# A change to a kernel

A Trainium2 kernel in raw Bass. Each change is traced through the code before it is run; then its result is given, and at the end why.

## The inputs

From the reference program:

~~~python
kernel_name = 'mk_macaron_d1_jaxref_r2_1cf9a4'
~~~

The reference program's inputs, by name, type and shape:

~~~text
L0_attn_x: float32 [4, 2048, 512]
L0_attn_ln_w: float32 [512]
L0_attn_ln_b: float32 [512]
L0_attn_W_in: float32 [2048, 512]
L0_attn_W_conv: float32 [1024, 4]
L0_attn_b_conv: float32 [1024]
L0_attn_W_xproj: float32 [64, 1024]
L0_attn_W_dt: float32 [1024, 32]
L0_attn_b_dt: float32 [1024]
L0_attn_A_log: float32 [1024, 16]
L0_attn_D_skip: float32 [1024]
L0_attn_W_out: float32 [512, 1024]
L0_ffn_W_r: float32 [512, 512]
L0_ffn_W_k: float32 [512, 512]
L0_ffn_W_v: float32 [512, 512]
L0_ffn_mu_r: float32 [512]
L0_ffn_mu_k: float32 [512]
~~~

## The kernel

This version passes the check below. Parts that the changes do not touch are left out, as marked.

~~~python
from contextlib import ExitStack
import concourse.bass as bass
from concourse import mybir
ALU = mybir.AluOpType
ACT = mybir.ActivationFunctionType
F32 = mybir.dt.float32
I32 = mybir.dt.int32
P = 128
T = 128
SEG = T + 1
EPS = 1e-5
RSQRT_GUESS = 1597463007.0
NEWTON = 3
class Marks:
    def __init__(self, sem, names):
        self.sem, self.names = sem, names.split() if isinstance(names, str) else names
        assert len(set(self.names)) == len(self.names)
    def at(self, chunk, name):
        return chunk * len(self.names) + (self.names.index(name) + 1)
def due(value):
    return not isinstance(value, int) or value > 0
def build(nc, x, mu_r, mu_k, w_r, w_k, w_v, ln_w, ln_b, w_in, w_conv, b_conv, w_x, w_dt, b_dt,
          a_log, d_skip, w_out, out):
    BATCHES, L, D = x.shape
    E, NS = a_log.shape
    R = w_dt.shape[0]
    KC = w_conv.shape[1]
    B = 2
    PAIRS = BATCHES // B
    NCH = L // T * PAIRS
    W = B * T
    CT, ET = D // P, E // P
    HT = ET // 2
    TB = W // P
    NSTEP = 2 * NS
# ... lines 36 to 47 stand in the diff
            return ctx.enter_context(nc.sbuf_tensor(name, shape, dt))
        def ps(name, shape):
# ... lines 50 to 56 stand in the diff
        win_sb = sb("win_sb", [P, CT, 2 * E])
        wx_sb = sb("wx_sb", [P, ET, XR])
        wdt_sb = sb("wdt_sb", [P, E])
        wout_sb = sb("wout_sb", [P, ET, D])
        ident = sb("ident", [P, P])
        vec = sb("vec", [P, 6, CT])
        conv_sb = sb("conv_sb", [P, ET, KC])
        evec = sb("evec", [P, 4, ET])
        neg_a = sb("neg_a", [P, ET, NS])
# ... lines 66 to 71 left out
        ffn_mix = [sb(f"ffn_mix{i}", [P, CT, W]) for i in range(2)]
        ffn_last = [sb(f"ffn_last{i}", [P, PAIRS, CT, B]) for i in range(2)]
        stats = [sb(f"stats{i}", [P, TB, 6]) for i in range(3)]
        mv = [sb(f"mv{i}", [P, TB, 2]) for i in range(3)]
        nv = [sb(f"nv{i}", [P, 2 * TB]) for i in range(3)]
        shift = [sb(f"shift{i}", [P, TB]) for i in range(2)]
        nt = [sb(f"nt{i}", [P, 2 * TB]) for i in range(3)]
        rs = [sb(f"rs{i}", [P, 2 * TB]) for i in range(3)]
        xn_col = sb("xn_col", [P, PAIRS, CT, W])
        xs_pad = sb("xs_pad", [P, 2, 2, B, T + KC - 1])
        xs_last = sb("xs_last", [P, PAIRS, ET, B, KC - 1])
# ... lines 83 to 112 stand in the diff
                       "pr0 pr1 pr2 pr3 rel0 sq0 rel1 sq1 th0 th1") for i in range(2)]
        f_dve = [Marks(sem(f"ffn{i}_dve"), "st0 st1 mv0 mv1 xk0 xk1 xk2 xk3 xr0 xr1 xr2 xr3 g0 g1"
                       + " o0 o1" * (i == 0)) for i in range(2)]
        f_pool = [Marks(sem(f"ffn{i}_pool"), ["v"] + newton + ["mean", "shift"] + ["o"] * (i == 1))
                  for i in range(2)]
        m_pe = Marks(sem("mamba_pe"), "T0 T1 xs0 xs1 xs2 xs3 xp")
        m_act = Marks(sem("mamba_act"), "xn0 xn1 xn2 xn3 raw0 lead0 last0 tapa0 tapb0 "
                      "raw1 lead1 last1 tapa1 tapb1 th0 th1 raw2 lead2 last2 tapa2 tapb2 "
                      "raw3 lead3 last3 tapa3 tapb3 th2 th3 xp")
        taps = [f"c{q}{c}" for q in range(KC - 1) for c in "ab"]
        m_dve = Marks(sem("mamba_dve"), ["st0", "st1", "mv0", "mv1", "in0", "in1", "ln0", "ln1"] + [
# ... lines 124 to 157 stand in the diff
            return mm[:, NUMBER[group] % BANKS, :]
        def bank_free(it, group):
            n = NUMBER[group] - BANKS
            while True:
                if n < 0:
                    n, it = n + SLOTS, it - 1
                if n < len(GROUPS):
                    _, off, marks, name = GROUPS[n]
                    if not isinstance(it, int) or 0 <= it + off < NCH:
                        return marks.sem, marks.at(it + off, name)
                if it < -2:
                    return None
                n -= BANKS
# ... lines 171 to 191 left out
        def _(sp):
            def rows_of(dram, k, pair, tb):
                return dram[B * pair + tb, bass.ds((k - pair) * (T // PAIRS), T), :]
            def load_x(k, pair):
                if due(count := m_pool.at(k - 1, "res")):
                    sp.wait_ge(m_pool.sem, count)
                    sp.sem_inc(passed_sp, 1)
                if due(count := m_dve.at(k - 1, "ln1")):
                    sp.wait_ge(m_dve.sem, count)
                    sp.sem_inc(passed_sp, 1)
                for tb in range(TB):
                    sp.dma_start(xin[:, tb, :], rows_of(x, k, pair, tb)).then_inc(x_loaded, 16)
            for i, v in ((0, mu_r), (1, mu_k), (4, ln_w), (5, ln_b)):
                sp.dma_start(vec[:, i, :], v).then_inc(v_loaded, 16)
            for i, v in ((0, b_conv), (1, b_dt), (2, d_skip)):
                sp.dma_start(evec[:, i, :], v).then_inc(v_loaded, 16)
            sp.dma_start(conv_sb[:, :, :], w_conv.rearrange("(t p) k -> p t k", p=P)).then_inc(v_loaded, 16)
            sp.dma_start(neg_a[:, :, :], a_log.rearrange("(t p) n -> p t n", p=P)).then_inc(v_loaded, 16)
            load_x(0, 0)
            for dst, src, loaded in ((wk_sb, w_k, wk_loaded), (wr_sb, w_r, wr_loaded),
                                     (wv_sb, w_v, wv_loaded), (win_sb, w_in, win_loaded),
                                     (wx_sb, w_x, wx_loaded)):
                sp.dma_start(dst[:, :, :], src.rearrange("(t p) n -> p t n", p=P)).then_inc(loaded, 16)
# ... lines 215 to 232 stand in the diff
                    sp.sem_inc(passed_sp, 1)
# ... lines 234 to 253 stand in the diff
        def _(pe):
            pe.wait_ge(init_pool, 3)
            def first(it):
                return isinstance(it, int) and it < 2
            def turn_rows(it, group, src, marks):
                for j in range(2):
                    if free := bank_free(it, group + f"T{j}"):
                        pe.wait_ge(*free)
                    o = bank(group + f"T{j}").rearrange("p (c w) -> p c w", c=2)
                    for c in range(2):
                        for tb in range(TB):
                            ct = 2 * j + c
                            last = pe.transpose(o[:, c, tb * P:(tb + 1) * P],
                                                src[:, tb, ct * P:(ct + 1) * P], ident[:, :])
                    last.then_inc(marks.sem, 1)
            def ffn_turn(it, i, k):
                pe.wait_ge(f_act[i].sem, f_act[i].at(k, "ln1"))
                turn_rows(it, f"f{i}", ffn_row[i], f_pe[i])
            def ffn_r(it, i, k, tb):
                pe.wait_ge(f_dve[i].sem, f_dve[i].at(k, "xr3"))
                if free := bank_free(it, f"f{i}r{tb}"):
                    pe.wait_ge(*free)
                if first(it):
                    pe.wait_ge(wr_loaded, 16)
                for ct in range(CT):
                    last = pe.matmul(bank(f"f{i}r{tb}"), mix(i, 0)[:, ct, tb * P:(tb + 1) * P],
                                     wr_sb[:, ct, :], start=ct == 0, stop=ct == CT - 1)
                last.then_inc(f_pe[i].sem, 1)
            def ffn_k(it, i, k, j):
                pe.wait_ge(f_dve[i].sem, f_dve[i].at(k, "xk3"))
                if free := bank_free(it, f"f{i}k{j}"):
                    pe.wait_ge(*free)
# ... lines 286 to 288 left out
                for c in range(2):
                    dt = 2 * j + c
                    for ct in range(CT):
                        last = pe.matmul(o[:, c, :], wk_sb[:, ct, dt * P:(dt + 1) * P],
                                         mix(i, 1)[:, ct, :], start=ct == 0, stop=ct == CT - 1)
                last.then_inc(f_pe[i].sem, 1)
            def ffn_v(it, i, k, tb):
                pe.wait_ge(f_act[i].sem, f_act[i].at(k, "sq1"))
                if free := bank_free(it, f"f{i}v{tb}"):
                    pe.wait_ge(*free)
                if first(it):
                    pe.wait_ge(wv_loaded, 16)
                for ct in range(CT):
                    last = pe.matmul(bank(f"f{i}v{tb}"), ffn_col[i][:, ct, tb * P:(tb + 1) * P],
                                     wv_sb[:, ct, :], start=ct == 0, stop=ct == CT - 1)
                last.then_inc(f_pe[i].sem, 1)
# ... lines 305 to 307 left out
            def project(it, group, e0, marks, pair):
                if free := bank_free(it, group):
                    pe.wait_ge(*free)
# ... lines 311 to 313 left out
                for c in range(2):
                    for ct in range(CT):
                        last = pe.matmul(o[:, c, :], win_sb[:, ct, e0 + c * P:e0 + (c + 1) * P],
                                         xn_col[:, pair, ct, :], start=ct == 0, stop=ct == CT - 1)
                last.then_inc(marks.sem, 1)
            def xs(it, k, j, pair):
                pe.wait_ge(m_act.sem, m_act.at(k, "xn3"))
# ... lines 321 to 323 left out
            def xproj(it, k, part):
                pe.wait_ge(m_dve.sem, m_dve.at(k, f"silu{2 * part + 1}"))
                if part == 0:
                    if free := bank_free(it, "xp"):
                        pe.wait_ge(*free)
                if first(it):
                    pe.wait_ge(wx_loaded, 16)
                for et in range(HT * part, HT * part + HT):
                    last = pe.matmul(bank("xp")[0:XR, 0:W], wx_sb[:, et, :], xc2[:, et, :],
# ... lines 333 to 346 stand in the diff
                    pe.wait_ge(*free)
                if first(it):
                    pe.wait_ge(wdt_loaded, 16)
                o = bank(f"dt{hf}_{j}").rearrange("p (c w) -> p c w", c=2)
                for c in range(2):
                    et = HT * hf + 2 * j + c
# ... lines 353 to 370 stand in the diff
                for c in range(2):
# ... lines 372 to 378 stand in the diff
                    pe.wait_ge(y_dve.sem, y_dve.at(k, "g3"))
                    if free := bank_free(it, f"o{tb}"):
                        pe.wait_ge(*free)
                if first(it):
                    pe.wait_ge(wout_loaded, 16)
                gated, half = ((u[:, 1, :, :], 1), (ffn_col[1], 0))[part]
                for e in range(HT):
                    last = pe.matmul(bank(f"o{tb}"), gated[:, e, tb * P:(tb + 1) * P],
                                     wout_sb[:, HT * half + e, :], start=part == 0 and e == 0,
# ... lines 388 to 415 stand in the diff
                        if s in (2, 3):
                            ffn_k(it, 0, f, s - 2)
                        if s in (4, 5):
                            ffn_r(it, 0, f, s - 4)
                    if scan and s in (7, 8):
                        dt_proj(it, it, 1, s - 7)
                    if front and s in (6, 7):
                        ffn_v(it, 0, f, s - 6)
                    if back and 8 <= s < 12:
                        out_proj(it, b, (s - 8) // 2, s % 2)
                    if front and s == 13:
                        mamba_turn(it, f)
                    if scan and s == 13:
# ... lines 429 to 437 stand in the diff
                        xs(it, f, (s - 13) // 2, 1 - pair)
                    if scan and s == 18:
                        z(it, 2, pair)
                    if back and s in (20, 21):
                        ffn_k(it, 1, b, s - 20)
                    if front:
                        if s in (22, 23):
                            xproj(it, f, s - 22)
                    if back and s == 23:
                        ffn_r(it, 1, b, 0)
                    if front and s == 24:
                        dt_proj(it, f, 0, 0)
                        dt_proj(it, f, 0, 1)
                    if back:
                        if s == 26:
# ... lines 453 to 467 stand in the diff
            act.wait_ge(v_loaded, 16 * 9)
            act.activation(neg_a[:, :, :], neg_a[:, :, :], ACT.Exp).then_inc(init_act, 1)
            act.wait_ge(init_act, 1)
            act.activation(neg_a[:, :, :], neg_a[:, :, :], ACT.Copy, scale=-1.0).then_inc(init_act, 1)
# ... lines 472 to 474 left out
            def ffn_norm(i, k, scanned=True):
# ... lines 476 to 485 left out
                for tb in range(TB):
                    act.activation(ffn_row[i][:, tb, :], (xin, xout)[i][:, tb, :], ACT.Identity,
                                   scale=rs[i][:, tb:tb + 1],
                                   bias=shift[i][:, tb:tb + 1]).then_inc(f_act[i].sem, 1)
            def ffn_columns(i, k, pair):
                if i == 1:
                    act.wait_ge(y_pe.sem, y_pe.at(k, "o1"))
                if due(count := f_pe[i].at(k - 1, "v1")):
                    act.wait_ge(f_pe[i].sem, count)
                for j in range(2):
                    act.wait_ge(f_pe[i].sem, f_pe[i].at(k, f"T{j}"))
                    for_j = ffn_col[i][:, 2 * j:2 * j + 2, :].rearrange("p c (b s) -> p (c b) s", b=B)
                    act.activation(for_j[:, :, 1:SEG],
                                   bank(f"f{i}T{j}").rearrange("p (q t) -> p q t", t=T),
                                   ACT.Copy).then_inc(f_act[i].sem, 1)
                both = ffn_col[i][:, :, :].rearrange("p c (b s) -> p (c b) s", b=B)
                last = ffn_last[i][:, pair, :, :].rearrange("p c b -> p (c b)").unsqueeze(2)
# ... lines 503 to 519 left out
                    act.wait_ge(h_pe.sem, h_pe.at(k + 1 if scanned else k, "sd1_1"))
# ... lines 521 to 551 left out
            def conv_start(k, j, pair):
# ... lines 553 to 561 left out
                act.activation(pad[:, :, KC - 1:], src.rearrange("p (q t) -> p q t", t=T),
                               ACT.Copy).then_inc(m_act.sem, 1)
                if due(count := m_act.at(k - 1, f"last{j}")):
                    act.wait_ge(m_act.sem, count)
                act.activation(pad[:, :, 0:KC - 1], hist, ACT.Copy).then_inc(m_act.sem, 1)
                act.wait_ge(m_act.sem, m_act.at(k, f"lead{j}"))
                act.activation(hist, pad[:, :, T:T + KC - 1], ACT.Copy).then_inc(m_act.sem, 1)
                if due(count := h_pool.at(k - 1, "u1")):
                    act.wait_ge(h_pool.sem, count)
                if due(count := h_act.at(k - 1, "dd1")):
                    act.wait_ge(h_act.sem, count)
                for c in range(2):
                    et = 2 * j + c
                    act.activation(xc2[:, et, :], src[:, c * W:(c + 1) * W], ACT.Identity,
                                   scale=conv_sb[:, et, KC - 1:KC],
                                   bias=evec[:, 0, et:et + 1]).then_inc(m_act.sem, 1)
            def conv_tanh(k, j):
# ... lines 579 to 581 left out
                elif due(count := m_dve.at(k - 1, f"silu{j + 2}")):
                    act.wait_ge(m_dve.sem, count)
                act.activation(ffn_row[0][:, j % 2, :], xc2[:, 2 * j:2 * j + 2, :].rearrange("p c w -> p (c w)"),
                               ACT.Tanh, scale=0.5).then_inc(m_act.sem, 1)
            def x_rows(k):
                act.wait_ge(m_pe.sem, m_pe.at(k, "xp"))
# ... lines 588 to 603 stand in the diff
                        act.wait_ge(decay_done, count)
                act.wait_ge(h_pe.sem, h_pe.at(k, f"dt{hf}_{j}"))
                for e in (2 * j, 2 * j + 1):
                    act.activation(delta[:, hf, e, :], bank(f"dt{hf}_{j}")[:, (e % 2) * W:(e % 2 + 1) * W],
                                   ACT.Identity,
                                   bias=evec[:, 1, HT * hf + e:HT * hf + e + 1]).then_inc(h_act.sem, 1)
            def softplus_exp(k, hf):
                if hf == 0:
                    if due(count := 2 * NSTEP * (k - 1) + NSTEP):
# ... lines 613 to 618 left out
                act.wait_ge(h_act.sem, h_act.at(k, f"xd{hf}"))
                act.activation(soft(hf), delta[:, hf, :, :].rearrange("p e w -> p (e w)"),
                               ACT.Abs).then_inc(h_act.sem, 1)
                act.wait_ge(h_act.sem, h_act.at(k, f"abs{hf}"))
                act.activation(soft(hf), soft(hf), ACT.Exp, scale=-1.0).then_inc(h_act.sem, 1)
            def softplus_ln(k, hf):
                act.wait_ge(h_act.sem, h_act.at(k, f"exp{hf}"))
                act.activation(soft(hf), soft(hf), ACT.Ln, bias=1.0).then_inc(h_act.sem, 1)
            def skip_columns(k, hf, fronted=True):
                if hf == 0:
# ... lines 629 to 631 left out
                    if due(count := h_pe.at(k - 1, "sd1_1")):
                        act.wait_ge(h_pe.sem, count)
                else:
                    if fronted:
                        act.wait_ge(f_pe[0].sem, f_pe[0].at(k + 1, "r1"))
                    act.wait_ge(h_pe.sem, h_pe.at(k, "sd0_1"))
                for e in range(HT):
# ... lines 639 to 649 stand in the diff
                    act.wait_ge(y_dve.sem, count)
                act.activation(gate[:, 2 * j:2 * j + 2, :].rearrange("p c w -> p (c w)"), bank(f"z{j}"),
                               ACT.Tanh, scale=0.5).then_inc(z_act.sem, 1)
            def first_decay(k, hf):
                act.wait_ge(h_pool.sem, h_pool.at(k, f"xa{hf}"))
                c = carry[:, hf, :, :, :].rearrange("p n e b -> p (n e b)")
                act.activation(c, c, ACT.Exp).then_inc(h_act.sem, 1)
            def decays(it, s, j):
                hf, n = divmod(s, NS)
# ... lines 659 to 661 left out
                if due(count := 2 * NSTEP * it + q - DBANKS + 1):
                    act.wait_ge(scan_done, count)
                for e in (2 * j, 2 * j + 1):
                    act.activation(decay[:, q % DBANKS, e % 2, :, 1:T], col3(delta[:, hf, e, :])[:, :, 1:T], ACT.Exp,
                                   scale=neg_a[:, HT * hf + e, n:n + 1]).then_inc(decay_done, 1)
            def save(it, s, pair):
                if due(count := 2 * (NSTEP * it + s + 1)):
                    act.wait_ge(scan_done, count)
                act.activation(state[:, pair, s, :, :], h[:, s % RING, :, :, T - 1], ACT.Copy).then_inc(saved, 1)
            def body(it, pair):
                scan, front, back, ahead = has(it, 0), has(it, 1), has(it, -1), has(it, 2)
                f, b = it + 1, it - 1
                other = (pair + 1) % PAIRS
                for s in range(NSTEP):
                    if scan:
                        decays(it, s, 0)
                        decays(it, s, 1)
                    if s < SAVE:
                        if back:
                            save(b, NSTEP - SAVE + s, other)
                    elif scan:
# ... lines 683 to 691 stand in the diff
                            ffn_before(0, f, 1)
                        if s == 4:
                            ffn_before(0, f, 0)
                    if scan and s == 4:
                        gate_tanh(it, 0)
                    if front:
# ... lines 698 to 701 left out
                    if scan:
# ... lines 703 to 711 left out
                        if s == 13:
                            skip_columns(it, 1, front)
                    if front:
                        if s == 16:
                            mamba_columns(f, other)
                        if s == 17:
                            conv_start(f, 0, other)
                    if scan and s == 16:
# ... lines 720 to 728 stand in the diff
                        ffn_columns(1, b, other)
                    if front and s in (19, 20):
                        conv_tanh(f, s - 19)
                    if back and s == 19:
                        ffn_before(1, b, 1, scan, front)
                    if scan and s == 21:
                        gate_tanh(it, 2)
                    if front and s in (21, 22):
                        conv_start(f, s - 19, other)
# ... lines 738 to 756 left out
                    if back and s == 31:
                        ffn_tanh(1, b, 1)
                    if front:
                        if s == 30:
# ... lines 761 to 767 stand in the diff
        def _(dve):
            dve.memset(decay[:, :, :, :, :], 0.0).then_inc(init_dve, 1)
            dve.wait_ge(v_loaded, 16 * 9)
            dve.tensor_scalar(vec[:, 2:4, :], vec[:, 0:2, :], -1.0, 1.0, ALU.mult,
                              ALU.add).then_inc(init_dve, 1)
            dve.tensor_scalar(evec[:, 3, :], evec[:, 2, :], 0.5, None, ALU.mult).then_inc(init_dve, 1)
            dve.wait_ge(init_dve, 3)
            def norm_stats(q, marks, k, src):
                for tb in range(TB):
                    dve.bn_stats(stats[q][:, tb, :], src[:, tb, :]).then_inc(marks.sem, 1)
                for tb in range(TB):
                    dve.wait_ge(marks.sem, marks.at(k, f"st{tb}"))
                    dve.sem_inc(passed_dve, 1)
                    dve.bn_aggr(mv[q][:, tb, :], stats[q][:, tb, :]).then_inc(marks.sem, 1)
            def normalise(q, pool_marks, marks, k, src, dst, r0):
                dve.wait_ge(pool_marks.sem, pool_marks.at(k, f"y{NEWTON - 1}"))
                for tb in range(TB):
                    dve.tensor_scalar(dst[:, tb, :], src[:, tb, :], mv[q][:, tb, 0:1],
                                      rs[q][:, r0 + tb:r0 + tb + 1], ALU.subtract,
                                      ALU.mult).then_inc(marks.sem, 1)
# ... lines 788 to 791 left out
            def ffn_mix_in(i, k, q):
                for ct in range(CT):
                    dve.wait_ge(f_act[i].sem, f_act[i].at(k, f"{'pr' if q == 0 else 'pk'}{ct}"))
                    m = col3(mix(i, q)[:, ct, :])
                    dve.scalar_tensor_tensor(out=m, in0=fcol(i, ct, 1), scalar=vec[:, q, ct:ct + 1],
                                             in1=m, op0=ALU.mult, op1=ALU.add).then_inc(f_dve[i].sem, 1)
            def ffn_gate(i, k, tb):
                dve.wait_ge(f_pe[i].sem, f_pe[i].at(k, f"v{tb}"))
                dve.wait_ge(f_act[i].sem, f_act[i].at(k, f"th{tb}"))
# ... lines 801 to 818 left out
                            dve.wait_ge(m_act.sem, m_act.at(k, f"tap{'ab'[c]}{j}"))
                        else:
                            dve.wait_ge(m_dve.sem, m_dve.at(k, f"c{q - 1}{'ab'[c]}{j}"))
# ... lines 822 to 830 left out
            def softplus_sum(k, hf):
                dve.wait_ge(h_act.sem, h_act.at(k, f"ln{hf}"))
                d = delta[:, hf, :, :].rearrange("p e w -> p (e w)")
                dve.scalar_tensor_tensor(out=d, in0=d, scalar=0.0,
                                         in1=soft(hf), op0=ALU.max,
                                         op1=ALU.add).then_inc(h_dve.sem, 1)
            def gate_silu(k, j):
                dve.wait_ge(z_act.sem, z_act.at(k, f"{j}"))
                g = gate[:, 2 * j:2 * j + 2, :].rearrange("p c w -> p (c w)")
                dve.scalar_tensor_tensor(out=g, in0=g, scalar=1.0, in1=bank(f"z{j}"), op0=ALU.add,
                                         op1=ALU.mult).then_inc(z_dve.sem, 1)
            def gate_y(k, j):
                dve.wait_ge(y_pe.sem, y_pe.at(k, f"T{j}"))
                dve.wait_ge(z_dve.sem, z_dve.at(k, f"{j}"))
# ... lines 845 to 852 left out
                dve.tensor_tensor(o, gate[:, 2 * j:2 * j + 2, :],
                                  bank(f"YT{j}").rearrange("p (c w) -> p c w", c=2),
                                  ALU.mult).then_inc(y_dve.sem, 1)
            def out_add(k, tb, pair):
                dve.wait_ge(y_pe.sem, y_pe.at(k, f"o{tb}"))
# ... lines 858 to 860 left out
                dve.scalar_tensor_tensor(out=xout[:, tb, :], in0=bank(f"o{tb}"), scalar=0.5,
                                         in1=res[:, pair, tb, :], op0=ALU.mult,
                                         op1=ALU.add).then_inc(y_dve.sem, 1)
            def scan(it, s, j):
                q = 2 * s + j
                if j == 0:
                    if due(count := 2 * NSTEP * it + 2 * s + 2):
                        dve.wait_ge(dbx_done, count)
                if due(count := NEXP * it + 2 * (q + 1)):
                    dve.wait_ge(decay_done, count)
# ... lines 871 to 902 stand in the diff
                    if back and s == 1:
                        gate_silu(b, 3)
                    if front:
                        if s == 2:
                            ffn_mix_in(0, f, 1)
                        if s == 3:
                            ffn_mix_in(0, f, 0)
                    if scn and s == 3:
# ... lines 911 to 917 stand in the diff
                        if s == 9:
                            ffn_gate(0, f, 0)
                        if s == 10:
# ... lines 921 to 923 left out
                            dve.wait_ge(f_dve[0].sem, f_dve[0].at(f, "o1"))
# ... lines 925 to 937 left out
                    if back and s == 14:
                        dve.wait_ge(y_dve.sem, y_dve.at(b, "x1"))
# ... lines 940 to 965 left out
        def _(pool):
# ... lines 967 to 1017 left out
            def ffn_add(k):
                pool.wait_ge(f_dve[1].sem, f_dve[1].at(k, "g1"))
                pool.tensor_tensor(xout[:, :, :], xout[:, :, :], ffn_row[1][:, :, :],
                                   ALU.add).then_inc(f_pool[1].sem, 1)
            def mamba_rstd(k):
# ... lines 1023 to 1025 left out
                pool.sem_inc(passed_pool, 1)
                pool.tensor_scalar(nv[2][:, 0:TB], mv[2][:, :, 1], 1.0, EPS, ALU.mult,
                                   ALU.add).then_inc(m_pool.sem, 1)
                pool.tensor_scalar(nv[2][:, TB:2 * TB], mv[2][:, :, 1], 1.0 + EPS, EPS * EPS, ALU.mult,
                                   ALU.add).then_inc(m_pool.sem, 1)
                rsqrt(2, m_pool, k, 2 * TB)
            def make_res(k, pair):
                pool.wait_ge(m_dve.sem, m_dve.at(k, "ln1"))
                pool.tensor_tensor(res[:, pair, :, :], res[:, pair, :, :], xin[:, :, :], ALU.add).then_inc(m_pool.sem, 1)
            def first_delta(k, hf):
                pool.wait_ge(h_dve.sem, h_dve.at(k, f"delta{hf}"))
                d0 = delta[:, hf, :, :].rearrange("p e (b t) -> p e b t", b=B)[:, :, :, 0]
                pool.tensor_tensor(carry[:, hf, :, :, :],
# ... lines 1039 to 1041 left out
                                   ALU.mult).then_inc(h_pool.sem, 1)
            def first_state(k, hf, pair):
                pool.wait_ge(h_act.sem, h_act.at(k, f"a0{hf}"))
                if due(count := NSTEP * (k - 2) + NS * (hf + 1)):
                    pool.wait_ge(saved, count)
                pool.tensor_tensor(carry[:, hf, :, :, :], carry[:, hf, :, :, :],
                                   state[:, pair, NS * hf:NS * (hf + 1), :, :],
                                   ALU.mult).then_inc(h_pool.sem, 1)
            def make_u(k, hf):
                pool.wait_ge(m_dve.sem, m_dve.at(k, "silu3"))
                if hf == 1:
                    if due(count := y_pe.at(k - 1, "half1")):
                        pool.wait_ge(y_pe.sem, count)
                pool.tensor_tensor(u[:, hf, :, :], delta[:, hf, :, :], xc2[:, HT * hf:HT * (hf + 1), :],
# ... lines 1056 to 1073 stand in the diff
                                   ALU.mult).then_inc(dbx_done, 1)
                pool.wait_ge(dbx_done, 2 * NSTEP * it + 2 * s + 1)
                first = h[:, s % RING, :, :, 0]
                pool.tensor_tensor(first, first, carry[:, hf, n, :, :], ALU.add).then_inc(dbx_done, 1)
            def body(it, pair):
                scn, front, back, ahead = has(it, 0), has(it, 1), has(it, -1), has(it, 2)
                f, b = it + 1, it - 1
                for s in range(NSTEP):
# ... lines 1082 to 1129 left out
~~~

## The check

Each version is built for the chip and then run in the instruction-level simulator with its race detector on. The run must end, and the outputs must be finite and agree with the reference within bounds. A version can fail by a data race, a semaphore race, a deadlock, NaN or inf, wrong values, a read of memory that it has not written, or a refusal by the build. The simulator fills memory that was never written with NaN and refuses most reads of bytes that still belong to an earlier tile.

## Change 1, to the kernel above

~~~diff
--- before.py
+++ after.py
@@ -36,12 +36,11 @@
     XR = R + 2 * NS
     NEXP, NSTT = NSTEP * HT, NSTEP * TB
     RING = 4
-    LAG = 2
-    SAVE = 3
+    SLOTS_BC = 4
+    KEEP = 2
     DBANKS = 2
+    SAVE = DBANKS // 2
     BANKS = 4
-    NBG = 2
-    NG = NSTEP // NBG
     assert TB == 2 and CT == 4 and HT == 4 and T == P and PAIRS == 2 and R == 32 and NS == 16 and XR == 64
     with ExitStack() as ctx:
         def sb(name, shape, dt=F32):
@@ -50,7 +49,7 @@
             return ctx.enter_context(nc.psum_tensor(name, shape, F32))
         def sem(name):
             return ctx.enter_context(nc.semaphore(name))
-        h_rows = ps("h_rows", [P, TB, 512])
+        y_acc = ps("y_acc", [P, TB, 512])
         decay = ps("decay", [P, DBANKS, 2, B, T])
         mm = ps("mm", [P, BANKS, 512])
         wr_sb, wk_sb, wv_sb = (sb(n, [P, CT, D]) for n in ("wr_sb", "wk_sb", "wv_sb"))
@@ -83,30 +82,29 @@
         xc2 = sb("xc2", [P, ET, W])
         gate = sb("gate", [P, ET, W])
         xdbl = sb("xdbl", [P, W])
-        c_rows = sb("c_rows", [P, PAIRS, TB, NS])
         delta = sb("delta", [P, 2, HT, W])
         u = sb("u", [P, 2, HT, W])
-        b_all = sb("b_all", [P, 2, NBG, W])
+        bc_all = sb("bc_all", [P, SLOTS_BC, 2, W])
         h = sb("h", [P, RING, HT, B, T])
         carry = sb("carry", [P, 2, NS, HT, B])
         state = sb("state", [P, PAIRS, NSTEP, HT, B])
-        y_rows = sb("y_rows", [P, 2, TB, 512])
-        b_dram = nc.dram_tensor("b_scratch", (NCH, NS * W), F32).ap()
+        y_rows = sb("y_rows", [P, TB, 512])
+        bc_dram = nc.dram_tensor("bc_scratch", (NCH, 2 * NS * W), F32).ap()
         v_loaded = sem("v_loaded")
         wk_loaded, wr_loaded, wv_loaded = sem("wk_loaded"), sem("wr_loaded"), sem("wv_loaded")
         win_loaded, wx_loaded = sem("win_loaded"), sem("wx_loaded")
         wdt_loaded, wout_loaded = sem("wdt_loaded"), sem("wout_loaded")
         x_loaded, out_stored = sem("x_loaded"), sem("out_stored")
-        b_stored = sem("b_stored")
-        b_loaded = [sem("b_loaded0"), sem("b_loaded1")]
+        bc_stored = sem("bc_stored")
+        bc_loaded = [sem(f"bc_loaded{i}") for i in range(SLOTS_BC)]
         init_pool, init_dve, init_act = sem("init_pool"), sem("init_dve"), sem("init_act")
         passed_sp, passed_dve, passed_pool = sem("passed_sp"), sem("passed_dve"), sem("passed_pool")
         decay_done = sem("decay_done")
         dbx_done = sem("dbx_done")
         scan_done = sem("scan_done")
         saved = sem("saved")
-        h_turned = sem("h_turned")
-        y_added = sem("y_added")
+        mult_done = sem("mult_done")
+        g_summed = sem("g_summed")
         newton = ["guess"] + [f"{q}{i}" for i in range(NEWTON) for q in ("yy", "vyy", "half", "y")]
         f_pe = [Marks(sem(f"ffn{i}_pe"), "T0 T1 k0 k1 r0 r1 v0 v1") for i in range(2)]
         f_act = [Marks(sem(f"ffn{i}_act"), "ln0 ln1 xn0 xn1 lead last pk0 pk1 pk2 pk3 "
@@ -124,34 +122,34 @@
             t for do in "t0 t1 s0 s1 t2 t3 s2 s3".split()
             for t in ([q + do[1] for q in taps] if do[0] == "t" else ["silu" + do[1]])])
         m_pool = Marks(sem("mamba_pool"), ["v", "v2"] + newton + ["res"])
-        h_pe = Marks(sem("half_pe"), "dt0_0 dt0_1 C sd0_0 sd0_1 dt1_0 dt1_1 sd1_0 sd1_1")
-        h_act = Marks(sem("half_act"), "xa0 xb0 xc0 xd0 abs0 exp0 ln0 da0 db0 dc0 dd0 C a00 ya0 yb0 "
-                      "xa1 xb1 xc1 xd1 abs1 exp1 ln1 a01 da1 db1 dc1 dd1 ya1 yb1")
+        h_pe = Marks(sem("half_pe"), "dt0_0 dt0_1 sd0_0 sd0_1 dt1_0 dt1_1 sd1_0 sd1_1")
+        h_act = Marks(sem("half_act"), "xa0 xb0 xc0 xd0 abs0 exp0 ln0 da0 db0 dc0 dd0 a00 "
+                      "xa1 xb1 xc1 xd1 abs1 exp1 ln1 a01 da1 db1 dc1 dd1")
         h_dve = Marks(sem("half_dve"), "delta0 delta1")
         h_pool = Marks(sem("half_pool"), "xa0 u0 carry0 xa1 u1 carry1")
         z_pe = Marks(sem("gate_pe"), "0 1 2 3")
         z_act = Marks(sem("gate_act"), "0 1 2 3")
         z_dve = Marks(sem("gate_dve"), "0 1 2 3")
+        y_act = Marks(sem("y_act"), "ya0 yb0 ya1 yb1")
         y_pe = Marks(sem("y_pe"), "T0 T1 T2 T3 o0 half1 o1")
         y_dve = Marks(sem("y_dve"), "g0 g1 g2 g3 x0 x1")
         GROUPS = [("f0T0", 1, f_act[0], "xn0"), ("f0T1", 1, f_act[0], "xn1"),
-                  ("z0", 0, z_dve, "0"), ("YT2", -1, y_dve, "g2"), ("YT3", -1, y_dve, "g3"),
+                  ("z0", 0, z_dve, "0"),
                   ("f0k0", 1, f_act[0], "rel0"), ("f0k1", 1, f_act[0], "rel1"),
-                  ("f0r0", 1, f_act[0], "th0"), ("f0r1", 1, f_act[0], "th1"),
+                  ("f0r0", 1, f_act[0], "th0"),
+                  ("YT2", -1, y_dve, "g2"), ("YT3", -1, y_dve, "g3"), ("f0r1", 1, f_act[0], "th1"),
                   ("f0v0", 1, f_dve[0], "g0"), ("dt1_0", 0, h_act, "xb1"),
                   ("f0v1", 1, f_dve[0], "g1"), ("dt1_1", 0, h_act, "xd1"), ("o0", -1, y_dve, "x0"),
                   ("o1", -1, y_dve, "x1"), ("mT0", 1, m_act, "xn1"), ("mT1", 1, m_act, "xn3"),
-                  ("z1", 0, z_dve, "1"), ("xs0", 1, m_act, "tapb0"), ("sd1_0", 0, h_act, "ya1"),
-                  ("sd1_1", 0, h_act, "yb1"), ("xs1", 1, m_act, "tapb1"),
+                  ("z1", 0, z_dve, "1"), ("xs0", 1, m_act, "tapb0"), ("xs1", 1, m_act, "tapb1"),
                   ("f1T0", -1, f_act[1], "xn0"), ("f1T1", -1, f_act[1], "xn1"),
                   ("xs2", 1, m_act, "tapb2"), ("z2", 0, z_dve, "2"), ("xs3", 1, m_act, "tapb3"),
                   ("f1k0", -1, f_act[1], "rel0"), ("f1k1", -1, f_act[1], "rel1"),
                   ("xp", 1, m_act, "xp"), ("f1r0", -1, f_act[1], "th0"),
                   ("dt0_0", 1, h_act, "xb0"), ("dt0_1", 1, h_act, "xd0"),
                   ("f1r1", -1, f_act[1], "th1"), ("f1v0", -1, f_dve[1], "g0"),
-                  ("f1v1", -1, f_dve[1], "g1"), ("C", 1, h_act, "C"), ("YT0", 0, y_dve, "g0"),
-                  ("YT1", 0, y_dve, "g1"), ("z3", 0, z_dve, "3"), ("sd0_0", 1, h_act, "ya0"),
-                  ("sd0_1", 1, h_act, "yb0")]
+                  ("f1v1", -1, f_dve[1], "g1"), ("YT0", 0, y_dve, "g0"),
+                  ("YT1", 0, y_dve, "g1"), ("z3", 0, z_dve, "3")]
         SLOTS = -(-len(GROUPS) // BANKS) * BANKS
         NUMBER = {g[0]: n for n, g in enumerate(GROUPS)}
         def bank(group):
@@ -215,18 +213,20 @@
             sp.wait_ge(init_pool, 2)
             sp.dma_start(wdt_sb[0:R, :], w_dt).then_inc(wdt_loaded, 16)
             sp.dma_start(wout_sb[:, :, :], w_out.rearrange("(t p) n -> p t n", p=P)).then_inc(wout_loaded, 16)
-            def load_b(k, j):
-                if j < 2:
+            def load_bc(k, j):
+                if j < SLOTS_BC:
                     if due(count := 16 * (k + 1)):
-                        sp.wait_ge(b_stored, count)
+                        sp.wait_ge(bc_stored, count)
                         sp.sem_inc(passed_sp, 1)
-                if due(count := 2 * NSTEP * k + 2 * NBG * (j - 1)):
+                if due(count := 2 * NSTEP * k + 2 * (j - SLOTS_BC + 1)):
                     sp.wait_ge(dbx_done, count)
                     sp.sem_inc(passed_sp, 1)
-                sp.dma_start(b_all[:, j % 2, :, :],
-                             b_dram[bass.ds(k, 1), j % (NS // NBG) * NBG * W:(j % (NS // NBG) + 1) * NBG * W]
-                             .rearrange("o (n w) -> o n w", n=NBG).broadcast_to([P, NBG, W])
-                             ).then_inc(b_loaded[j % 2], 16)
+                if due(count := NSTEP * k + (j - SLOTS_BC + 1)):
+                    sp.wait_ge(mult_done, count)
+                    sp.sem_inc(passed_sp, 1)
+                row = bc_dram[bass.ds(k, 1), :].rearrange("o (q n w) -> o q n w", q=2, n=NS)[:, :, j % NS, :]
+                sp.dma_start(bc_all[:, j % SLOTS_BC, :, :],
+                             row.broadcast_to([P, 2, W])).then_inc(bc_loaded[j % SLOTS_BC], 16)
             def body(it, pair):
                 if has(it, -2):
                     sp.wait_ge(f_pool[1].sem, f_pool[1].at(it - 2, "o"))
@@ -234,20 +234,21 @@
                     for tb in range(TB):
                         sp.dma_start(rows_of(out, it - 2, pair, tb), xout[:, tb, :]).then_inc(out_stored, 16)
                 if has(it, 0):
-                    for j in range(2, 11):
-                        load_b(it, j)
+                    for j in range(3, 22):
+                        load_bc(it, j)
                 if has(it, 2) and has(it, 1):
                     load_x(it + 2, pair)
                 if has(it, 0):
-                    for j in range(11, NG):
-                        load_b(it, j)
+                    for j in range(22, NSTEP):
+                        load_bc(it, j)
                 if has(it, 1):
                     sp.wait_ge(m_act.sem, m_act.at(it + 1, "xp"))
                     sp.sem_inc(passed_sp, 1)
-                    sp.dma_start(b_dram[bass.ds(it + 1, 1), :].rearrange("o (n w) -> (o n) w", n=NS),
-                                 xdbl[R:R + NS, :]).then_inc(b_stored, 16)
-                    load_b(it + 1, 0)
-                    load_b(it + 1, 1)
+                    sp.dma_start(bc_dram[bass.ds(it + 1, 1), :].rearrange("o (n w) -> (o n) w", n=2 * NS),
+                                 xdbl[R:XR, :]).then_inc(bc_stored, 16)
+                    load_bc(it + 1, 0)
+                    load_bc(it + 1, 1)
+                    load_bc(it + 1, 2)
             run(body, sp)
             sp.wait_ge(out_stored, 16 * TB * NCH)
         @block.tensor
@@ -333,14 +334,6 @@
                                      start=et == 0, stop=et == ET - 1)
                 if part == 1:
                     last.then_inc(m_pe.sem, 1)
-            def turn_c(it, k):
-                pe.wait_ge(m_act.sem, m_act.at(k, "xp"))
-                if free := bank_free(it, "C"):
-                    pe.wait_ge(*free)
-                for tb in range(TB):
-                    last = pe.transpose(bank("C")[:, tb * P:(tb + 1) * P],
-                                        xdbl[:, tb * P:(tb + 1) * P], ident[:, :])
-                last.then_inc(h_pe.sem, 1)
             def dt_proj(it, k, hf, j):
                 pe.wait_ge(m_act.sem, m_act.at(k, "xp"))
                 if free := bank_free(it, f"dt{hf}_{j}"):
@@ -353,18 +346,19 @@
                     last = pe.matmul(o[:, c, :], wdt_sb[:, et * P:(et + 1) * P], xdbl[:, :],
                                      start=True, stop=True)
                 last.then_inc(h_pe.sem, 1)
-            def turn_skip(it, k, hf, tb):
+            def sum_skip(k, hf):
                 pe.wait_ge(h_act.sem, h_act.at(k, f"dd{hf}"))
-                if free := bank_free(it, f"sd{hf}_{tb}"):
-                    pe.wait_ge(*free)
-                for e in range(HT):
-                    last = pe.transpose(bank(f"sd{hf}_{tb}")[:, e * P:(e + 1) * P],
-                                        ffn_mix[1][:, e, tb * P:(tb + 1) * P], ident[:, :])
-                last.then_inc(h_pe.sem, 1)
+                for tb in range(TB):
+                    if due(count := y_act.at(k - 1 + hf, f"y{'ab'[tb]}{1 - hf}")):
+                        pe.wait_ge(y_act.sem, count)
+                    for e in range(HT):
+                        last = pe.matmul(y_acc[:, tb, e * P:(e + 1) * P], ffn_mix[1][:, e, tb * P:(tb + 1) * P],
+                                         ident[:, :], start=e == 0, stop=False, is_transpose=True,
+                                         skip_group_check=True)
+                    last.then_inc(h_pe.sem, 1)
             def turn_y(it, k, j):
                 hf = j // 2
-                if due(count := NSTT * k + TB * NS * (hf + 1)):
-                    pe.wait_ge(y_added, count)
+                pe.wait_ge(y_act.sem, y_act.at(k, f"yb{hf}"))
                 if free := bank_free(it, f"YT{j}"):
                     pe.wait_ge(*free)
                 o = bank(f"YT{j}").rearrange("p (c w) -> p c w", c=2)
@@ -372,7 +366,7 @@
                     e = 2 * (j % 2) + c
                     for tb in range(TB):
                         last = pe.transpose(o[:, c, tb * P:(tb + 1) * P],
-                                            y_rows[:, hf, tb, e * P:(e + 1) * P], ident[:, :])
+                                            y_rows[:, tb, e * P:(e + 1) * P], ident[:, :])
                 last.then_inc(y_pe.sem, 1)
             def out_proj(it, k, tb, part):
                 if part == 0:
@@ -388,28 +382,30 @@
                                      stop=part == 1 and e == HT - 1)
                 if part == 1 or tb == 1:
                     last.then_inc(y_pe.sem, 1)
-            def turn_h(it, s, tb):
-                if tb == 0:
-                    if due(count := 2 * (NSTEP * it + s + 1)):
-                        pe.wait_ge(scan_done, count)
-                if due(count := NSTT * it + TB * (s - 1) + tb + 1):
-                    pe.wait_ge(y_added, count)
-                for e in range(HT):
-                    last = pe.transpose(h_rows[:, tb, e * P:(e + 1) * P],
-                                        h[:, s % RING, e, tb, :], ident[:, :])
-                last.then_inc(h_turned, 1)
+            def sum_g(it, s):
+                n = s % NS
+                if due(count := NSTEP * it + s + 1):
+                    pe.wait_ge(mult_done, count)
+                for tb in range(TB):
+                    for e in range(HT):
+                        last = pe.matmul(y_acc[:, tb, e * P:(e + 1) * P], h[:, s % RING, e, tb, :],
+                                         ident[:, :], start=False, stop=n == NS - 1, is_transpose=True,
+                                         skip_group_check=True)
+                last.then_inc(g_summed, 1)
             def body(it, pair):
                 scan, front, back = has(it, 0), has(it, 1), has(it, -1)
                 f, b = it + 1, it - 1
                 for s in range(NSTEP):
-                    if scan:
-                        turn_h(it, s, 0)
-                        turn_h(it, s, 1)
+                    if s == 0:
+                        if back:
+                            sum_g(b, NSTEP - 1)
+                    elif scan and s % NS not in (1, 2):
+                        sum_g(it, s - 1)
                     if front and s == 0:
                         ffn_turn(it, 0, f)
                     if scan and s == 0:
                         z(it, 0, pair)
-                    if back and s == 2:
+                    if back and s == 5:
                         turn_y(it, b, 2)
                         turn_y(it, b, 3)
                     if front:
@@ -429,9 +425,6 @@
                         z(it, 1, pair)
                     if front and s in (14, 15):
                         xs(it, f, s - 14, 1 - pair)
-                    if scan and s == 14:
-                        turn_skip(it, it, 1, 0)
-                        turn_skip(it, it, 1, 1)
                     if back and s == 15:
                         ffn_turn(it, 1, b)
                     if front and s in (17, 19):
@@ -453,15 +446,14 @@
                             ffn_r(it, 1, b, 1)
                         if s in (27, 28):
                             ffn_v(it, 1, b, s - 27)
-                    if front and s == 28:
-                        turn_c(it, f)
                     if scan and s == 30:
                         turn_y(it, it, 0)
                         turn_y(it, it, 1)
                         z(it, 3, pair)
-                    if front and s == 31:
-                        turn_skip(it, f, 0, 0)
-                        turn_skip(it, f, 0, 1)
+                    if scan and s % NS == 2:
+                        sum_skip(it, s // NS)
+                        sum_g(it, s - 2)
+                        sum_g(it, s - 1)
             run(body, pe)
         @block.scalar
         def _(act):
@@ -588,16 +580,9 @@
                 if due(count := h_pe.at(k - 1, "dt1_1")):
                     act.wait_ge(h_pe.sem, count)
                 if due(count := 16 * k):
-                    act.wait_ge(b_stored, count)
+                    act.wait_ge(bc_stored, count)
                 act.activation(xdbl[0:XR, :], bank("xp")[0:XR, 0:W], ACT.Copy,
                                scale=xscale[:, 0:1]).then_inc(m_act.sem, 1)
-            def keep_c(k, pair):
-                act.wait_ge(h_pe.sem, h_pe.at(k, "C"))
-                if due(count := NSTT * (k - 1)):
-                    act.wait_ge(y_added, count)
-                act.activation(c_rows[:, pair, :, :],
-                               bank("C").rearrange("p (q c) -> p q c", c=P)[:, 0:TB, R + NS:XR],
-                               ACT.Copy).then_inc(h_act.sem, 1)
             def softplus_x(k, hf, j):
                 if j == 0:
                     if due(count := NEXP * (k - 1) + NEXP // 2 * (hf + 1)):
@@ -639,11 +624,13 @@
                     et = HT * hf + e
                     act.activation(ffn_mix[1][:, e, :], xc2[:, et, :], ACT.Copy,
                                    scale=evec[:, 3, et:et + 1]).then_inc(h_act.sem, 1)
-            def skip_rows(k, hf, tb):
-                act.wait_ge(h_pe.sem, h_pe.at(k, f"sd{hf}_{tb}"))
-                if due(count := y_pe.at(k - 1, f"T{2 * hf + 1}")):
+            def keep_y(k, hf):
+                if due(count := NSTEP * k + NS * (hf + 1)):
+                    act.wait_ge(g_summed, count)
+                if due(count := y_pe.at(k - 1 + hf, f"T{3 - 2 * hf}")):
                     act.wait_ge(y_pe.sem, count)
-                act.activation(y_rows[:, hf, tb, :], bank(f"sd{hf}_{tb}"), ACT.Copy).then_inc(h_act.sem, 1)
+                for tb in range(TB):
+                    act.activation(y_rows[:, tb, :], y_acc[:, tb, :], ACT.Copy).then_inc(y_act.sem, 1)
             def gate_tanh(k, j):
                 act.wait_ge(z_pe.sem, z_pe.at(k, f"{j}"))
                 if due(count := y_dve.at(k - 1, f"g{j}")):
@@ -683,9 +670,10 @@
                         save(it, s - SAVE, pair)
                     if back and s == 2:
                         gate_tanh(b, 3)
-                    if scan and s == 2:
-                        skip_rows(it, 0, 0)
-                        skip_rows(it, 0, 1)
+                    if back and s == KEEP:
+                        keep_y(b, 1)
+                    if scan and s == NS + KEEP:
+                        keep_y(it, 0)
                     if front:
                         if s == 2:
                             ffn_columns(0, f, other)
@@ -720,9 +708,6 @@
                         gate_tanh(it, 1)
                     if back and s == 18:
                         ffn_norm(1, b, scan)
-                    if scan and s == 18:
-                        skip_rows(it, 1, 0)
-                        skip_rows(it, 1, 1)
                     if front and s == 18:
                         conv_start(f, 1, other)
                     if back and s == 18:
@@ -761,7 +746,6 @@
                             softplus_ln(f, 0)
                         if s == 31:
                             skip_columns(f, 0)
-                            keep_c(f, other)
                             first_decay(f, 0)
             run(body, act)
         @block.vector
@@ -871,32 +855,29 @@
                 hs = h[:, s % RING, 2 * j:2 * j + 2, :, :].rearrange("p e b t -> p (e b t)")
                 dve.tensor_tensor_scan(hs, decay[:, q % DBANKS, :, :, :].rearrange("p e b t -> p (e b t)"),
                                        hs, 0.0, ALU.mult, ALU.add).then_inc(scan_done, 1)
-            def add_y(it, s, tb, pair):
-                hf, n = divmod(s, NS)
-                if due(count := NSTT * it + TB * s + tb + 1):
-                    dve.wait_ge(h_turned, count)
-                if n == 0:
-                    dve.wait_ge(h_act.sem, h_act.at(it, f"yb{hf}"))
-                else:
-                    if due(count := NSTT * it + TB * (s - 1) + tb + 1):
-                        dve.wait_ge(y_added, count)
-                yy = y_rows[:, hf, tb, :]
-                dve.scalar_tensor_tensor(out=yy, in0=h_rows[:, tb, :],
-                                         scalar=c_rows[:, pair, tb, n:n + 1],
-                                         in1=yy, op0=ALU.mult, op1=ALU.add).then_inc(y_added, 1)
+            def weigh(it, s):
+                if due(count := 2 * (NSTEP * it + s + 1)):
+                    dve.wait_ge(scan_done, count)
+                if due(count := NSTEP * it + s + 1):
+                    dve.wait_ge(saved, count)
+                dve.wait_ge(bc_loaded[s % SLOTS_BC], it * (16 * NSTEP // SLOTS_BC) + 16 * (s // SLOTS_BC + 1))
+                hs = h[:, s % RING, :, :, :]
+                cc = bc_all[:, s % SLOTS_BC, 1, :].rearrange("p (b t) -> p b t", b=B)
+                dve.tensor_tensor(hs, hs, cc.unsqueeze(1).broadcast_to([P, HT, B, T]),
+                                  ALU.mult).then_inc(mult_done, 1)
             def body(it, pair):
                 scn, front, back, ahead = has(it, 0), has(it, 1), has(it, -1), has(it, 2)
                 f, b = it + 1, it - 1
                 other = (pair + 1) % PAIRS
                 for s in range(NSTEP):
-                    for tb in range(TB):
-                        if scn:
-                            scan(it, s, tb)
-                        if s < LAG:
-                            if back:
-                                add_y(b, NSTEP - LAG + s, tb, other)
-                        elif scn:
-                            add_y(it, s - LAG, tb, pair)
+                    if scn:
+                        scan(it, s, 0)
+                        scan(it, s, 1)
+                    if s == 0:
+                        if back:
+                            weigh(b, NSTEP - 1)
+                    elif scn:
+                        weigh(it, s - 1)
                     if back and s == 0:
                         gate_y(b, 0)
                         gate_y(b, 1)
@@ -911,7 +892,7 @@
                         gate_silu(it, 0)
                     if scn and s == 15:
                         gate_silu(it, 1)
-                    if back and s == 3:
+                    if back and s == 6:
                         gate_y(b, 2)
                         gate_y(b, 3)
                     if front:
@@ -1056,18 +1037,13 @@
                                    ALU.mult).then_inc(h_pool.sem, 1)
             def products(it, s, pair):
                 hf, n = divmod(s, NS)
-                if due(count := NSTT * it + TB * (s - RING + 1)):
-                    pool.wait_ge(h_turned, count)
+                if due(count := NSTEP * it + s - RING + 1):
+                    pool.wait_ge(g_summed, count)
                     pool.sem_inc(passed_pool, 1)
-                if due(count := NSTEP * it + s - RING + 1):
-                    pool.wait_ge(saved, count)
-                    pool.sem_inc(passed_pool, 1)
-                j = s // NBG
-                if s % NBG == 0:
-                    pool.wait_ge(b_loaded[j % 2], it * (16 * NG // 2) + 16 * (j // 2 + 1))
+                pool.wait_ge(bc_loaded[s % SLOTS_BC], it * (16 * NSTEP // SLOTS_BC) + 16 * (s // SLOTS_BC + 1))
                 if n == 0:
                     pool.wait_ge(h_pool.sem, h_pool.at(it, f"carry{hf}"))
-                bb = b_all[:, j % 2, s % NBG, :].rearrange("p (b t) -> p b t", b=B)
+                bb = bc_all[:, s % SLOTS_BC, 0, :].rearrange("p (b t) -> p b t", b=B)
                 pool.tensor_tensor(h[:, s % RING, :, :, :],
                                    u[:, hf, :, :].rearrange("p e (b t) -> p e b t", b=B),
                                    bb.unsqueeze(1).broadcast_to([P, HT, B, T]),
~~~

### Trace

1. Hunks in order.
 - Constants: `LAG`, `NBG` and `NG` go; `SLOTS_BC = 4`, `KEEP = 2`, `SAVE = 1` arrive.
 - PSUM: `h_rows` becomes `y_acc`, same shape.
 - SBUF and DRAM: `c_rows` goes, `b_all` becomes `bc_all`, `y_rows` loses its half axis, and the scratch holds B and C.
 - Semaphores: `h_turned` and `y_added` give way to `mult_done` and `g_summed`; `bc_loaded` has four.
 - Marks and `GROUPS`: `C` and `sd*` leave the banks; `y_act` is new; `YT2`/`YT3` move later.
 - SP: `load_bc` for each state.
 - PE: `turn_c`, `turn_skip` and `turn_h` go; `sum_skip` and `sum_g` accumulate into `y_acc`.
 - ACT: `keep_c` and `skip_rows` go; `keep_y` is added at s 2 and 18.
 - DVE: `add_y` becomes `weigh`, in place on `h`; `gate_y(b, 2..3)` moves to s 6.
 - Pool: `products` waits on `g_summed` and `bc_loaded`.

2. Loads. For j = 4 the slot is 0, and `load_bc` waits `dbx_done` 64k+2 and `mult_done` 32k+1. Those are both products increments and the weigh of state 0, the last readers of slot 0. For j = 0 the waits are 64k−6 and 32k−3, which cover state 28 of the chunk before. Each slot gets 8 loads per chunk, so `it * 128 + 16 * (s // 4 + 1)` is the right count. Only one load per slot is in flight, so no partial count can pass. The slice runs from `R` to `XR`, 32 rows, matching `n=2 * NS`. Reads of `[:, :, j % NS, :]` give B in index 0 and C in index 1. The scratch rewrite is per-chunk, so no overlap arises.

3. Accumulation. Each `y_acc[:, tb, :]` is 512 fp32, one 2 KiB bank. `start=e == 0` clears that bank's bits; e = 1..3 overwrite where the bits are clear, and later `start=False` writes add. The Trainium skill says that 1- or 2-byte transposes never accumulate and that an fp32 transpose does set the bit. The operands here are F32, so the scheme is consistent with that statement, though fp32 transpose adding is not stated outright.

4. The `h` ring. `products(s)` waits `g_summed` 32it+s−3, which means `sum_g(s-4)` is done; slot s%4 was last used by s−4. The dropped `saved` wait is carried by `weigh`, which waits `saved` 32it+s+1 before multiplying, and `sum_g` follows `mult_done`. Does `weigh(it, s-1)` starve? ACT's `save(it, s-1)` waits `scan_done` 2s, and DVE issues those scans at step s−1. That closes.

5. Order of sums on PE. At s = 0 comes `sum_g(b, 31)`; s = 1 and 2 skip the top call; the end of s = 2 runs `sum_skip(it, 0)`, `sum_g` 0 and 1; s = 3 runs 2; s = 15 runs 14; s = 16 runs 15; the end of s = 18 runs `sum_skip(it, 1)`, 16 and 17. Each state is summed once, so `g_summed` reaches 32 per chunk. The `h_pe` order dt0, sd0, dt1, sd1 fits the calls at 24, 2, 7/8 and 18. `y_rows`, now shared, is guarded both ways: `keep_y(k,0)` waits `T3` of k−1, and `keep_y(k,1)` waits `T1` of k.

6. Is `keep_y(b, 1)` at ACT s = 2 reachable? It needs `g_summed` 32b+32, i.e. `sum_g(b, 31)` at PE s = 0, which needs `weigh(b, 31)` at DVE s = 0 and `save(b, 31)` at ACT s = 0. All precede, so it is reachable.

7. Is `keep_y(it, 0)` at ACT s = 18 reachable? Take it = 1, with scan and back both true (`NCH` is at least 2 because `PAIRS == 2`). It waits
`act.wait_ge(g_summed, count)` with count = 32·1 + 16 = 48, the increment of `sum_g(1, 15)`. PE issues that at the top of s = 16.
 Before it, at PE s = 15, stands `ffn_turn(it, 1, b)`, whose first line is `pe.wait_ge(f_act[i].sem, f_act[i].at(k, "ln1"))`, here for i = 1, k = 0. At that point PE has issued sums only up to `sum_g(1, 14)`, so `g_summed` stands at 47.

8. Who posts `ln1` of `f_act[1]` for chunk 0? The two ACT Identity activations into `ffn_row[1]` under `ffn_norm`, called as `if back and s == 18: ffn_norm(1, b, scan)`. In the ACT body this call stands after the new `if scan and s == NS + KEEP: keep_y(it, 0)`, in the same step. Lines 476 to 485 inside `ffn_norm` are left out, but the printed tail carries the increments and no other call for i = 1 is printed.
 So ACT stands in `keep_y` waiting for 48; PE stands in `ffn_turn` waiting for an ACT instruction behind that wait. ACT and PE each run their instruction stream in order, and the PE reorder window pulls only LDWEIGHTS ahead, never a later MATMUL past a blocked one. The cycle is closed.

9. Did the earlier code avoid it? `skip_rows(it, 1, ...)` stood after `ffn_norm` in step 18 and waited for `sd1_*`, issued at PE s = 14, ahead of `ffn_turn`. ACT could therefore run three steps ahead of PE. Reaching ACT s = 18 in the new code needs scan 17, hence products 17 and `g_summed` 32it+14, which PE has already posted. So ACT does arrive at the blocking wait, and nothing frees it.

10. Remaining place: `sum_skip(it, 0)` moved from s = 31 to the end of s = 2, behind `ffn_k(it, 0, f, 0)` at PE s = 2. It reads `ffn_mix[1]`, which `skip_columns(it, 1)` shares with FFN 0, judging by its wait on `f_pe[0]` `r1`. If `ffn_before(0, f, 1)` writes that buffer and waits `sd0_1`, then `ffn_k` would wait on it in turn, another cycle; without the wait it would be a race. The deciding lines (`mix`, 503 to 519) are left out, so this stays open.

11. Weighing. The cycle of steps 7 and 8 does not depend on timing: it is met at it = 1, or at the build if the loop is analysed there. The doubt of step 10 could bring an earlier stop, most likely of the same kind, or a race. The forecast is a deadlock between ACT's `keep_y(it, 0)` and PE's `ffn_turn(it, 1, b)`.

Verdict before the run: it deadlocks (chance of passing: 4 in 100).

### Result

The version deadlocked.

~~~text
DeadlockException: Deadlock detected!
simulate(): machine quiescent with 11 timeline(s) still parked — deadlock:
  Core 0: PE waits for ACT, ACT waits for PE.
  The program has branches, so an instruction said to be still to come may never run.
  Core 0: PE is stuck at I-2577 (EventSemaphore, just before kernel.py:267): ffn1_act (Sem130) is 0 and must be >= 2. ACT I-6371 (Activation, kernel.py:479) would add 1, but comes 4 instructions after I-6366, where ACT is stuck; 119 more instructions would add to it.
  Core 0: ACT is stuck at I-6366 (EventSemaphore, just before kernel.py:633): g_summed (Sem126) is 47 and must be >= 48. PE I-2595 (Matmult, kernel.py:391) would add 1, but comes 16 instructions after I-2577, where PE is stuck; 144 more instructions would add to it.
  Core 0: PL is stuck at I-13946 (EventSemaphore, just before kernel.py:1047): g_summed (Sem126) is 47 and must be >= 48. PE I-2595 (Matmult, kernel.py:391) would add 1, but comes 16 instructions after I-2577, where PE is stuck; 144 more instructions would add to 
~~~

## Trying a fix

Steps 7 and 8 found this cycle: ACT's `g_summed` 47 of 48 is `keep_y(1, 0)`, PE's `ffn1_act` 0 of 2 is `ffn_turn(1, 1, 0)`. `ffn_norm` must precede `keep_y(it, 0)`; the place of the old `skip_rows(it, 1, ...)` supplies that and stays ahead of `ffn_before`.

~~~diff
--- before.py
+++ after.py
@@ -673,6 +673,4 @@
                     if back and s == KEEP:
                         keep_y(b, 1)
-                    if scan and s == NS + KEEP:
-                        keep_y(it, 0)
                     if front:
                         if s == 2:
@@ -709,4 +707,6 @@
                     if back and s == 18:
                         ffn_norm(1, b, scan)
+                    if scan and s == NS + KEEP:
+                        keep_y(it, 0)
                     if front and s == 18:
                         conv_start(f, 1, other)
~~~

ACT posts both `ln` marks, PE passes `ffn_turn`, and `sum_g(it, 15)` lets `keep_y` run. `sum_skip(it, 1)` then gets `yb0`, and `tapb1` for `z(it, 2)` follows `keep_y`. Pool now needs PE at step s−3, where it needed s−4; a left-out Pool or DVE placement after step 18 could still close a cycle. A race at `ffn_mix[1]`, hidden by the stop, is the other risk. A pass is more likely than not. Chance of passing: 74 in 100.

The patched version passed the check.

The run confirms that `keep_y(it, 0)` behind `ffn_norm(1, b, scan)` ends the cycle and that nothing else in the check fails; the patched version was not run on a chip. It cures the fault and gives up only `keep_y`'s earlier place in its step. Issuing `ffn_turn` behind `sum_g(it, 15)` would also break the cycle. The forecast's "Pool now needs PE at step s−3" fails for `products(it, 20)`: `sum_g(it, 16)` stands at the end of step 18, which is s−2.

## Why change 1 failed

The deciding rule comes from the code and the message: each queue's wait needs an increment queued behind the other's wait. Before the change `skip_rows(it, 1, ...)` came after `ffn_norm` and waited on marks issued ahead of `ffn_turn`. The Trainium skill's page on debugging hangs lists unsatisfiable semaphore waits as a cause, so a chip would likely hang too (not run).

The trace in hindsight. Steps 7 and 8 decided the case. One false step: step 4, "waits `scan_done` 2s", holds only for chunk 0; the code gives `2 * (NSTEP * it + s + 1)`, so for `save(it, s-1)` it is 64·it + 2s. Its conclusion stands. Step 8 leans on the printed tail of `ffn_norm`; step 10 rested on left-out lines. The first result settles step 10's cycle: PE had passed s = 2 and stuck at s = 15 of chunk 1. The race half is cleared only as far as the simulator, since the patched version leaves `sum_skip` as it was. Step 3's fp32 adding is likewise not settled for a chip.

To carry over. When a change puts a new cross-engine wait into an engine's step, check whether the awaited increment sits on the other engine behind a wait that only later instructions of this engine can satisfy, counting the step numbers on both queues.
